# Tensor-engine filler matmuls at the start and before the last rows, and a separate finer-grained path for the last chunk

A Trainium2 kernel in raw Bass for eight cores, reviewed for correctness before it was run.

## The reference

~~~python
import numpy as np
import jax
import jax.numpy as jnp
def _softmax(x, axis=-1):
    return jax.nn.softmax(x, axis=axis)
def _gelu(x):
    return jax.nn.gelu(x, approximate=True)
def _silu(x):
    return jax.nn.silu(x)
def _sigmoid(x):
    return jax.nn.sigmoid(x)
def _layernorm(x, axis=-1, eps=1e-5):
    m = jnp.mean(x, axis=axis, keepdims=True)
    v = jnp.var(x, axis=axis, keepdims=True)
    return (x - m) / jnp.sqrt(v + eps)
def _scatter_add(tgt, idx, src, axis=0):
    return tgt.at[idx].add(src)
def _segment_sum(src, seg, n):
    return jax.ops.segment_sum(src, seg, n)
kernel_name = 'mk_seq_postln_d1_jaxref_1024_cd08b8'
def setup_inputs(seed: int = 0):
    np.random.seed(seed)
    _w = jnp.asarray
    def _L0_attn_setup():
        import jax, jax.numpy as jnp
        import numpy as np
        D_MODEL = 1024
        EXPAND = 2
        D_INNER = D_MODEL * EXPAND
        C = 8
        B, T = (4, 2048)
        key = jax.random.key(seed)
        ks = jax.random.split(key, 8)
        x = jax.random.normal(ks[0], (B, T, D_MODEL), jnp.float32)
        a = np.log(1.0 / np.exp(np.log(0.999) / C) - 1.0)
        b = np.log(1.0 / np.exp(np.log(0.9) / C) - 1.0)
        omega = (a + (b - a) * jax.random.uniform(ks[1], (1, 1, D_INNER))).astype(jnp.float32)
        s = 0.02
        Win = (jax.random.normal(ks[2], (2 * D_INNER, D_MODEL)) * s).astype(jnp.float32)
        Wl = (jax.random.normal(ks[3], (D_INNER, D_INNER)) * s).astype(jnp.float32)
        bl = jnp.zeros((D_INNER,), jnp.float32)
        Wv = (jax.random.normal(ks[4], (D_INNER, D_INNER)) * s).astype(jnp.float32)
        bv = jnp.zeros((D_INNER,), jnp.float32)
        Wout = (jax.random.normal(ks[5], (D_MODEL, D_INNER)) * s).astype(jnp.float32)
        return dict(x=x, omega=omega, Win=Win, Wl=Wl, bl=bl, Wv=Wv, bv=bv, Wout=Wout)
    _L0_attn_in = _L0_attn_setup()
    def _L0_ffn_setup():
        import jax, jax.numpy as jnp
        import numpy as np
        B, S, D_IN, D_OUT = (16, 4096, 1024, 1024)
        ACT_BITS = 8
        QB = float(2 ** (ACT_BITS - 1) - 1)
        key = jax.random.key(seed)
        k1, k2, k3 = jax.random.split(key, 3)
        x = jax.random.normal(k1, (B, S, D_IN), dtype=jnp.float32)
        ternary_weight = jax.random.randint(k2, (D_OUT, D_IN), 0, 3, dtype=jnp.int32)
        bias = jax.random.normal(k3, (D_OUT,), dtype=jnp.float32)
        act_scale = (jnp.max(jnp.abs(x)) / QB).astype(jnp.float32)
        return {'x': x, 'ternary_weight': ternary_weight, 'bias': bias, 'act_scale': act_scale}
    _L0_ffn_in = _L0_ffn_setup()
    _d = {
        "L0_attn_x": _L0_attn_in["x"],
        "L0_attn_omega": _L0_attn_in["omega"],
        "L0_attn_Win": _L0_attn_in["Win"],
        "L0_attn_Wl": _L0_attn_in["Wl"],
        "L0_attn_bl": _L0_attn_in["bl"],
        "L0_attn_Wv": _L0_attn_in["Wv"],
        "L0_attn_bv": _L0_attn_in["bv"],
        "L0_attn_Wout": _L0_attn_in["Wout"],
        "L0_ffn_ternary_weight": _L0_ffn_in["ternary_weight"],
        "L0_ffn_bias": _L0_ffn_in["bias"],
        "L0_ffn_act_scale": _L0_ffn_in["act_scale"],
    }
    _x0 = _d["L0_attn_x"]
    _d["L0_attn_x"] = jax.random.normal(jax.random.fold_in(jax.random.key(seed), 1), (8, 2048, 1024), dtype=_x0.dtype)
    del _x0
    return _d
def reference(L0_attn_x, L0_attn_omega, L0_attn_Win, L0_attn_Wl, L0_attn_bl, L0_attn_Wv, L0_attn_bv, L0_attn_Wout, L0_ffn_ternary_weight, L0_ffn_bias, L0_ffn_act_scale):
    def _L0_attn_ref(x, omega, Win, Wl, bl, Wv, bv, Wout):
        import jax, jax.numpy as jnp
        import numpy as np
        D_MODEL = 1024
        EXPAND = 2
        D_INNER = D_MODEL * EXPAND
        C = 8
        B, T = (4, 2048)
        xz = jnp.einsum('btd,ed->bte', x, Win)
        xi, z = jnp.split(xz, 2, axis=-1)
        log_lam = -C * jax.nn.softplus(omega) * jax.nn.sigmoid(jnp.einsum('bti,ji->btj', xi, Wl) + bl)
        lam = jnp.exp(log_lam)
        v = jnp.einsum('bti,ji->btj', xi, Wv) + bv
        h0 = xi[:, 0]
        def step(h_prev, inp):
            x_t, v_t, lam_t = inp
            vh = jnp.sum(v_t * h_prev, axis=-1, keepdims=True)
            vv = jnp.sum(v_t * v_t, axis=-1, keepdims=True)
            Qh = h_prev - 2.0 * v_t * (vh / vv)
            h = lam_t * Qh + (1.0 - lam_t) * x_t
            return (h, h)
        xs = (jnp.swapaxes(xi[:, 1:], 0, 1), jnp.swapaxes(v[:, 1:], 0, 1), jnp.swapaxes(lam[:, 1:], 0, 1))
        _, hs = jax.lax.scan(step, h0, xs)
        h = jnp.concatenate([h0[:, None], jnp.swapaxes(hs, 0, 1)], axis=1)
        return jnp.einsum('bti,di->btd', jax.nn.silu(z) * h, Wout)
    def _L0_ffn_ref(x, ternary_weight, bias, act_scale):
        import jax, jax.numpy as jnp
        import numpy as np
        B, S, D_IN, D_OUT = (16, 4096, 1024, 1024)
        ACT_BITS = 8
        QB = float(2 ** (ACT_BITS - 1) - 1)
        scale = jnp.maximum(act_scale, 1e-05)
        x_int = jnp.clip(jnp.round(x / scale), -QB, QB)
        x_dq = jnp.nan_to_num(x_int * scale, nan=0.0, posinf=10000.0, neginf=-10000.0)
        w = ternary_weight.astype(jnp.float32) - 1.0
        return jnp.einsum('bsi,oi->bso', x_dq, w) + bias
    x = L0_attn_x
    x = _layernorm(x + _L0_attn_ref(x, L0_attn_omega, L0_attn_Win, L0_attn_Wl, L0_attn_bl, L0_attn_Wv, L0_attn_bv, L0_attn_Wout), axis=-1)
    x = _layernorm(x + _L0_ffn_ref(x, L0_ffn_ternary_weight, L0_ffn_bias, L0_ffn_act_scale), axis=-1)
    return x
~~~

## The kernel before

This version passed the check below.

Parts that the change does not touch are left out, as marked.

~~~python
import numpy as np
import concourse.bass as bass
import concourse.mybir as mybir
from concourse.bass_utils import run_bass_kernel_spmd
F32 = mybir.dt.float32
F32R = mybir.dt.float32r
BF16 = mybir.dt.bfloat16
I32 = mybir.dt.int32
AL = mybir.AluOpType
AF = mybir.ActivationFunctionType
X = mybir.AxisListType.X
ENGS = ("tensor", "vector", "scalar", "gpsimd", "sync")
SEM = {"tensor": "pe", "vector": "dv", "scalar": "ac", "gpsimd": "po"}
D = 1024
N = 2048
T = 2048
L = 128
NIC = N // 128
NDC = D // 128
NCH = T // L
H = 1024
RND = 12582912.0
TB = 512
BASE = 16512
KB = 1024
class Queue:
    def __init__(self):
        self.ops = {e: [] for e in ENGS}
        self.count = {}
        self.seen = {e: {} for e in ENGS}
    def do(self, eng, fn, waits=(), inc=True, sem=None, by=1):
        need = []
        for t in waits:
            if t is None:
                continue
# ... lines 36 to 46 left out
def build():
    nc = bass.Bass("TRN2", target_bir_lowering=False)
    q = Queue()
    def dram(name, shape, dt, kind="Internal"):
        return nc.dram_tensor(name, shape, dt, kind=kind)
# ... lines 52 to 76 left out
    LA = L + 1
    QS = [at("QS%d" % h, [128, H], F32, 196.5 + 4 * h) for h in range(2)]
    PL = at("PL", [128, NIC * NCH], F32, 204.5)
    IDE = at("IDE", [128, 128], F32, 205.5)
    IDB = at("IDB", [128, 128], BF16, 206)
    CSL2 = at("CSL2", [128, 128], F32, 206.25)
    COLS = at("COLS", [128, 3 * NIC], F32, 206.75)
    WOM2 = at("WOM2", [128, NIC], F32, 207)
    WOMN = at("WOMN", [128, NIC], F32, 207.0625)
    ONE = at("ONE", [128, 1], F32, 207.25)
    SCL = at("SCL", [128, 1], F32, 207.28125)
    RSC = at("RSC", [128, 1], F32, 207.3125)
    VVD = at("VVD", [128, 1], F32, 207.34375)
    DVN = at("DVN", [128, 1], F32, 207.375)
    DVP = at("DVP", [128, 1], F32, 207.40625)
    STT = [at("STT%d" % i, [128, 16], F32, 207.4375 + 0.0625 * i) for i in range(2)]
    BL = COLS[:, 0:NIC]
    BV = COLS[:, NIC:2 * NIC]
    WOM = COLS[:, 2 * NIC:3 * NIC]
    XH = [at("XH%d" % i, [128, T], F32R, 8 * i) for i in range(NDC)]
    XL = [at("XL%d" % i, [128, T], F32R, 64 + 8 * i) for i in range(NDC)]
    XRAW = [at("XRAW%d" % i, [128, T], F32, 128 + 8 * i) for i in range(2)]
    XMSK = at("XMSK", [128, T], I32, 144)
    WRAW = [at("WRAW%d" % i, [128, D], F32, 152.25 + 4 * i) for i in range(2)]
    WMSK = at("WMSK", [128, D], I32, 160.25)
    WH = [at("WH%d" % i, [128, D], F32R, 164.25 + 4 * i) for i in range(2)]
    WL = [at("WL%d" % i, [128, D], F32R, 172.25 + 4 * i) for i in range(2)]
    XF = [at("XF%d" % i, [128, T], F32, 180.25 + 8 * i) for i in range(2)]
    ZOUT = at("ZOUT", [128, T], F32, 180.25)
    TS = [at("TS%d" % i, [128, D], F32, 128 + 4 * i) for i in range(2)]
    CO = at("CO", [128, 8 * D], BF16, 136.25)
    GRAW = [at("GRAW%d" % i, [128, 4, TB], F32, kb) for i, kb in enumerate((196.5, 188.5))]
    XC_KB = [128.0625, 0, 64, 16, 80, 32, 96]
    XC = [at("XC%d" % m, [128, NDC * 2 * TB], BF16, XC_KB[m]) for m in range(7)]
    RING = 6
    WC_KB = [144.25, 148.25, 188.5, 152.25, 156.25, 160.25]
    WC = [at("WC%d" % i, [128, 2 * D], BF16, WC_KB[i]) for i in range(RING)]
    G2KB = [[112, 116, 120.03125, 124.0625, 164.25, 56],
            [168.25, 172.25, 176.28125, 180.3125, 184.3125, 60]]
    GT = [[at("G%s%d" % (n, p), [128, 8 * LA if n in ("GE", "RE") else H], F32, G2KB[p][i])
           for i, n in enumerate(("LS", "GE", "RE", "NC", "PS", "V"))]
          for p in range(2)]
    PAT = at("PAT", [128, 8 * LA], BF16, 52)
    ORAW = at("ORAW", [128, D], F32, 192.5)
    OOUT = at("OOUT", [128, 2 * D], BF16, 48)
    WO = [at("WO%d" % i, [128, 2 * D], BF16, (16, 80, 32, 96)[i // 4] + 4 * (i % 4)) for i in range(NIC)]
    WFF = [at("WFF%d" % i, [128, 2 * D], BF16, kb) for i, kb in enumerate((112, 116, 124.0625, 168.25))]
    K = at("K", [128, NIC * L], F32, 128.0625)
    A = [at("A%d" % i, [128, NIC * LA], F32, kb) for i, kb in enumerate((136.0625, 64))]
    M = at("M", [128, NIC * L], F32, 0)
    Z = at("Z", [128, NIC * L], F32, 8)
    MASK = at("MASK", [128, NIC * LA], BF16, 72.0625)
    GHL = [at("GHL%d" % i, [128, 2 * NIC * L], BF16, kb) for i, kb in enumerate((152.25, 144.25))]
    PP = [at("PP%d" % i, [128, 256], F32, 48 + i) for i in range(2)]
    XT = [at("XT%d" % i, [128, 128], F32, 50 + 0.5 * i) for i in range(2)]
    SCG = at("SCG", [128, 128], F32, 51)
    R1 = at("R1", [128, D], F32, 160.25)
    XTM = [at("XTM%d" % i, [128, D], F32, 188.5 + 4 * i) for i in range(2)]
    Y1 = [at("Y1%d" % i, [128, D], F32, kb) for i, kb in enumerate((164.25, 184.3125))]
    OUT = [at("OUT%d" % i, [128, D], F32, kb) for i, kb in enumerate((120.03125, 176.28125))]
    BFN = at("BFN", [128, D], F32, 172.25)
    XNT = at("XNT", [128, D], BF16, 76.125)
    QB = at("QB", [128, D], BF16, 52)
    UB = SCG
    A3 = [a[:, :].rearrange("p (i t) -> p i t", t=LA) for a in A]
    AU = [a[:, :, 1:LA] for a in A3]
    STATE = [a[:, :, 0] for a in A3]
    pb = [nc.alloc_psum_tensor("pb%d" % i, [128, 512], F32) for i in range(8)]
    free = [None] * 8
    def pe(out, lhsT, rhs, start, stop, waits=(), inc=False):
        return q.do("tensor", lambda e: e.matmul(out, lhsT, rhs, start=start, stop=stop),
                    waits, inc)
    def tr(out, src, ident, waits=(), inc=True):
        return q.do("tensor", lambda e: e.transpose(out, src, ident), waits, inc)
    def dve(fn, waits=()):
        return q.do("vector", fn, waits)
    def act(out, src, func, waits=(), bias=None, scale=None):
        kw = {}
        if bias is not None:
            kw["bias"] = bias
        if scale is not None:
            kw["scale"] = scale
        return q.do("scalar", lambda e: e.activation(out, src, func, **kw), waits)
    def dma(dst, src, sem, waits=(), eng="sync"):
        return q.do(eng, lambda e: e.dma_start(dst, src), waits, sem=sem, by=16)
    def tt(out, a, b, op, waits=()):
        return dve(lambda e: e.tensor_tensor(out, a, b, op), waits)
    t_split_free = [None, None]
    t_raw = [None] * NDC
    t_xh = [None] * NDC
    t_xl = [None] * NDC
    t_wraw = {}
    t_wh = {}
    t_wl = {}
    t_wmm = [None] * (2 * NIC)
    def cut(dc):
        n = {0: 4, 1: 2}.get(dc, 1)
        return [slice(i * T // n, (i + 1) * T // n) for i in range(n)]
    def load_x(dc):
        t_raw[dc] = [dma(XRAW[dc % 2][:, c], d_xfm[dc * 128:(dc + 1) * 128, c],
                         "lx%d" % (dc % 2) + (str(i) if dc < 2 else ""),
                         (t_xl[dc - 2][-1],) if dc > 1 else ())
                     for i, c in enumerate(cut(dc))]
    def split_x(dc):
        s = dc % 2
        prev = (t_xh[dc - 1][-1], t_xl[dc - 1][-1]) if dc else ()
        t_xh[dc], t_xl[dc] = [], []
        for c, t_r in zip(cut(dc), t_raw[dc]):
            t_m = dve(lambda e, c=c: e.tensor_scalar(XMSK[:, c], XRAW[s].bitcast(I32)[:, c], -4096,
                                                     None, AL.bitwise_and), (t_r,) + prev)
            msk = XMSK.bitcast(F32)[:, c]
            t_xh[dc].append(act(XH[dc][:, c], msk, AF.Copy, (t_m,)))
            t_xl[dc].append(tt(XL[dc][:, c], XRAW[s][:, c], msk, AL.subtract, (t_m,)))
    WCUT = (slice(0, 128), slice(128, D))
    def load_w(ec, part=None):
        if part is not None:
            c = WCUT[part]
            t_wraw[ec, part] = dma(WRAW[ec % 2][:, c], d_win[EC[ec]][:, c], "lw%d%d" % (ec % 2, part))
        else:
            t_wraw[ec, 0] = dma(WRAW[ec % 2][:, :], d_win[EC[ec]], "lw%d" % (ec % 2), (t_wl[ec - 2, 1],))
    t_mask = ()
    def split_w(ec, part=None):
        nonlocal t_mask
        s = ec % 2
        c = slice(0, D) if part is None else WCUT[part]
        k = part or 0
        done = t_wmm[ec - 2] if ec > 1 else None
        t_m = dve(lambda e: e.tensor_scalar(WMSK[:, c], WRAW[s].bitcast(I32)[:, c], -4096, None,
                                            AL.bitwise_and), (t_wraw[ec, k],) + t_mask)
        msk = WMSK.bitcast(F32)[:, c]
        t_wh[ec, k] = act(WH[s][:, c], msk, AF.Copy, (t_m, done))
        t_wl[ec, k] = tt(WL[s][:, c], WRAW[s][:, c], msk, AL.subtract, (t_m, done))
        t_mask = (t_wh[ec, k], t_wl[ec, k])
        t_wh[ec, 1], t_wl[ec, 1] = t_mask
    def mm_in(ec, dc):
# ... lines 212 to 215 left out
        wl = WL[s][:, dc * 128:(dc + 1) * 128]
        n = len(t_xh[dc])
        tok = None
        for i, (lhs, rhs, tw, tx) in enumerate(((wh, XH, t_wh[ec, k], t_xh[dc]),
                                                (wh, XL, None, t_xl[dc]),
                                                (wl, XH, t_wl[ec, k], None))):
# ... lines 222 to 228 left out
    EC = [p // 2 + 8 * (p % 2) for p in range(NIC)] + list(range(NIC, 2 * NIC))
# ... lines 230 to 257 left out
    XSUM = ((2, 0, AL.subtract), (1, 3, AL.subtract), (0, 3, AL.add), (3, None, None),
            (0, None, None), (2, 3, AL.add), (0, 1, AL.add))
    WSUM = ((3, None, None), (0, None, None), (0, 3, AL.add), (0, 1, AL.add),
# ... lines 261 to 306 left out
    WJOBS = [(jc, kind, half) for jc in range(8) for kind in range(2) for half in range(2)]
# ... lines 308 to 330 left out
    t_old = None
    def prep_load(job, ws=()):
        nonlocal t_old
        raw = ORAW[:, :] if job < NIC else ORAW.bitcast(I32)[:, :]
        src = d_wo[job] if job < NIC else d_wf[(job - NIC) * 128:(job - NIC + 1) * 128, :]
        t_old = dma(raw, src, "lo", (t_ocv,) + ws)
    def prep_split(job, ws=()):
        nonlocal t_ocv
        if job < NIC:
# ... lines 340 to 342 left out
        else:
            raw = ORAW.bitcast(I32)[:, :]
            t_ocv = dve(lambda e: e.tensor_scalar_add(OOUT[:, 0:D], raw, -1.0), (t_old, t_ost))
    def prep_store(job):
        nonlocal t_ost
        if job < NIC:
# ... lines 349 to 351 left out
    QUADS = [(h, jc, kind) for h in range(2) for jc in range(8) for kind in range(2)]
    NQ = len(QUADS)
# ... lines 354 to 367 left out
    t_sg = [None, None]
    def bank(qi, m):
        return (7 * qi + m) % 8 if qi < NQ - 1 else 1 + m % 5
    def load_xc(h, m, part):
# ... lines 372 to 422 left out
    def evac_quad(qi, m):
# ... lines 424 to 433 left out
        if qi < 2:
            old = [(t_in_pe,) + t_zfree] * 2
        def last(out, sc, ws):
            return dve(lambda e: e.scalar_tensor_tensor(out, ps, sc, out, AL.add, AL.add),
                       (tok, t_con) + ws)
# ... lines 439 to 472 left out
    def forget(qi, p):
# ... lines 474 to 479 left out
        old = tuple(t_gst[p]) + tuple(t_val[p]) + ((t_in_pe,) + t_zfree if qi < 2 else ())
        t = act(gps[:, :], gps[:, :], AF.Sigmoid, ws)
        sc, sn = WOM2[:, jc:jc + 1], WOMN[:, jc:jc + 1]
        t_ls = act(gls[:, :], gps[:, :], AF.Exp, (t, t_wom) + old, scale=sc)
        t_ge = act(ge[:, :, 1:LA], c3(gps), AF.Exp, (t,), scale=sc)
        t_re = act(re[:, :, 1:LA], c3(gps), AF.Exp, (t,), scale=sn)
        yield
        if h == 0:
            t_ls = dve(lambda e: e.memset(gls[:, 0:1], 0.0), (t_ls,))
        t_n = dve(lambda e: e.scalar_tensor_tensor(gnc[:, :], gls[:, :], -1.0, gnc[:, :],
                                                   AL.add, AL.mult), (t_ls, t_xn[p]))
        t_z = dve(lambda e: e.memset(c3(gls)[:, :, 0], 0.0), (t_ls, t_n))
        t_g0 = dve(lambda e: e.memset(ge[:, :, 0], 0.0), old)
        t_r0 = dve(lambda e: e.memset(re[:, :, 0], 0.0), old)
        yield
        t_ge = dve(lambda e: e.tensor_tensor_scan(gge[:, :], gge[:, :], PAT[:, :], 0.0,
                                                  AL.mult, AL.add), (t_g0, t_ge, t_pat))
        yield
        t_re = dve(lambda e: e.tensor_tensor_scan(gre[:, :], gre[:, :], PAT[:, :], 0.0,
                                                  AL.mult, AL.add), (t_r0, t_re))
        yield
        t_p = dve(lambda e: e.tensor_tensor_scan(gps[:, 1:H], gls[:, 0:H - 1], gnc[:, 0:H - 1], 0.0,
                                                 AL.mult, AL.subtract), (t_z, t_n, t_ge, t_re))
        t_p0 = dve(lambda e: e.memset(c3(gps)[:, :, 0], 0.0), (t_p,))
        t_m = dve(lambda e: e.scalar_tensor_tensor(c3(gnc), c3(gnc), -1.0, re[:, :, 1:LA],
                                                   AL.mult, AL.mult), (t_p, t_re))
        pl = PL[:, jc * NCH + 8 * h:jc * NCH + 8 * h + 8]
        t_pl = dve(lambda e: e.tensor_copy(pl, ge[:, :, L]), (t_ge,))
        toks[p] = [t_ge, t_re, t_p, t_p0, t_m]
    def values(qi, p):
# ... lines 510 to 514 left out
        t_ge, t_re, t_p, t_p0, t_m = toks[p]
        t_g = tt(c3(gls), c3(gls), ge[:, :, 1:LA], AL.mult, (t_ge, t_gz[p]))
        if j == 0:
            t_qs[h] = tt(QS[h][:, :], gv[:, :], gps[:, :], AL.mult, ws + (t_p0,) + t_gr_free[0])
            t_gfree[p] = t_qs[h]
        else:
            t_q = tt(gps[:, :], gv[:, :], gps[:, :], AL.mult, ws + (t_p0,))
            t_gfree[p] = t_qs[h] = tt(QS[h][:, :], QS[h][:, :], gps[:, :], AL.add, (t_q, t_qs[h]))
        yield
        t_k = tt(ge[:, :, 0:L], c3(gv), ge[:, :, 0:L], AL.mult, ws + (t_ge, t_g, t_pl))
        yield
        t_a = tt(c3(gv), c3(gv), re[:, :, 0:L], AL.mult, (t_re, t_k, t_m, t_gfree[p]))
        t_val[p] = (t_k, t_a, t_m, t_g)
    def put(names, p, qi):
        h, jc, _ = QUADS[qi]
        cs = slice(8 * h, 8 * h + 8)
        gls, gge, gre, gnc, gps, gv = GT[p]
        for n in names:
            i = "kamg".index(n)
            src = (c3(gge, LA)[:, :, 0:L], c3(gv), c3(gnc), c3(gls))[i]
            tok = toks[p][4] if n == "m" else t_val[p][i]
            t_gst[p][i] = dma((d_k, d_a, d_m, d_g)[i][cs, :, jc + 8 * p, :].rearrange("c p t -> p c t"),
                              src, "s%s%d" % (n, p), (tok,))
        if jc == 7:
            t_gall[h] += [t_gst[p]["kamg".index(n)] for n in names]
    def v3(buf):
        return buf[:, :].rearrange("p (c t) -> p c t", t=L)
    def early():
        for g in range(3):
            load_wc(g)
        load_xc(0, 0, 0)
        load_xc(0, 0, 1)
    t_one = dve(lambda e: e.memset(ONE[:, :], 1.0))
    act(VVD[:, :], ONE[:, :], AF.Copy, (t_one,))
    load_w(0, 0)
    load_x(0)
    load_w(1, 0)
    load_w(0, 1)
    load_w(1, 1)
    load_x(1)
    dma(COLS[:, :], d_cols[:, :], "lc")
    dma(SCL[:, :], d_sc[:, :], "lc")
    dma(IDE[:, :], c_id[:, :], "lc")
    t_con = dma(CSL2[:, :], c_sl2[:, :], "lc")
    split_w(0, 0)
    split_x(0)
    split_w(1, 0)
    split_w(0, 1)
    split_w(1, 1)
    for dc in range(NDC):
        if dc:
            split_x(dc)
        if dc + 2 < NDC:
            load_x(dc + 2)
        for ec in range(2):
            t_wmm[ec] = mm_in(ec, dc)
        if dc == 3:
            load_w(2)
            load_w(3)
    t_e = act(WOM2[:, :], WOM, AF.Exp, (t_con,))
    t_e = act(WOM2[:, :], WOM2[:, :], AF.Ln, (t_e,), bias=1.0)
    t_e = dve(lambda e: e.tensor_scalar_mul(WOM2[:, :], WOM2[:, :], -8.0), (t_e,))
    t_wom = dve(lambda e: e.tensor_scalar_mul(WOMN[:, :], WOM2[:, :], -1.0), (t_e,))
    t_c = dve(lambda e: e.tensor_copy(IDB[:, :], IDE[:, :]), (t_con,))
    t_c = dve(lambda e: e.tensor_scalar_max(SCL[:, :], SCL[:, :], 1e-5), (t_con,))
    t_con2 = dve(lambda e: e.reciprocal(RSC[:, :], SCL[:, :]), (t_c,))
    WAT = {p: 1 for p in (3, 5, 6, 7, 9, 10, 11, 13, 14, 15, 16, 17, 19, 23, 27, 29)}
    WAT.update({p: 2 for p in (18, 20, 21, 22, 24, 25, 26, 28)})
    BUFS = [0 if n < 12 else 1 - n % 2 for n in range(32)]
    wdone = 0
    def more_loads(p):
        nonlocal wload
        while wload < min(32, wdone + 2):
            b = BUFS[wload]
            if b in BUFS[wdone:wload] or (b and p <= NIC):
# ... lines 590 to 595 left out
    for p in range(2, 2 * NIC):
# ... lines 597 to 611 left out
        t_dc = []
        for dc in range(NDC):
            t_wmm[p] = mm_in(p, dc)
            t_dc.append(t_wmm[p])
    t_dcl = t_dc
    t_in_pe = t_wmm[2 * NIC - 1]
    t_ld = {}
    t_use = {}
    old = ()
    def load_c(name, c, ws=()):
        dst, src = {"K": (v3(K), d_k), "A": (AU[c % 2], d_a), "M": (v3(M), d_m), "Z": (v3(Z), d_g)}[name]
        t_ld[name, c] = dma(dst, src[c], "c" + name + (str(c % 2) if name == "A" else ""),
                            ws + (tuple(t_gall[1]) if c == 8 else ()))
# ... lines 625 to 638 left out
    def gram(c):
# ... lines 640 to 646 left out
        qs = QS[c // 8][:, (c % 8) * L:(c % 8 + 1) * L]
        t_use["A", c] = pe(ps[:, 0:1], qs, ONE[:, :], not c, True, (t_qs[c // 8], t_con2), inc=True)
        if c + 1 < NCH:
            load_c("K", c + 1, (t_use["A", c],))
    def chain_prep(c):
        ps = pb[7][:, 1:LA]
        t = tt(SCG[:, :], ps, IDE[:, :], AL.mult,
               (t_use["A", c], t_gam.get(c - 1), t_ost))
        t = dve(lambda e: e.reduce_sum(VVD[:, :], SCG[:, :], X), (t,))
        t = dve(lambda e: e.reciprocal(DVN[:, :], VVD[:, :]), (t,))
        t_s = dve(lambda e: e.scalar_tensor_tensor(PP[0][:, 0:128], ps, DVN[:, :], CSL2[:, :],
                                                   AL.mult, AL.mult), (t, chain.get("xm"), t_con))
        t = dve(lambda e: e.tensor_scalar_mul(DVP[:, :], DVN[:, :], -2.0), (t,))
        t_ub[c] = dve(lambda e: e.tensor_scalar(UB[:, :], pb[7][:, 0:1].broadcast_to([128, 128]),
                                                DVP[:, :], None, AL.mult), (t,))
        chain.update(s=t_s, c=c, g=t_ub[c])
    def chain_step(k):
        nonlocal t_free6
        c = chain["c"]
        xm = pb[7][:, 256:384]
        if k == 0:
            t = tr(pb[6][:, 128:256], PP[0][:, 0:128], IDE[:, :], (chain["s"], t_free6) + free[6])
            t_a = act(PP[0][:, 128:256], pb[6][:, 128:256], AF.Copy, (t, chain.get("sq")))
            t_x = tt(XT[1][:, :], pb[6][:, 128:256], IDE[:, :], AL.add, (t_a, t_gam.get(c - 1)))
            chain.update(pp=t_a, x=t_x, fr6=(t_x,))
            return
        if k <= 6:
            src, dst = PP[(k - 1) % 2], PP[k % 2]
            ws = (chain["pp"], chain["s"]) + tuple(chain["fr6"])
            n = 256 if k < 6 else 128
            t = pe(pb[6][:, 0:128], src[:, 128:256], src[:, 0:128], True, True, ws, inc=True)
            if k < 6:
                t = pe(pb[6][:, 128:256], src[:, 0:128], src[:, 128:256], True, True, (), inc=True)
            t_new = act(dst[:, 0:n], pb[6][:, 0:n], AF.Copy, (t, chain.get("xm")))
        if k >= 2:
            src = PP[(k - 1) % 2]
            xa, xb = XT[(k - 1) % 2], XT[k % 2]
            t_m = pe(xm, src[:, 0:128], xa[:, :], True, True,
                     (chain["pp"], chain["x"], chain["g"]), inc=True)
            t_x = tt(xb[:, :], xm, xa[:, :], AL.add, (t_m,))
            chain.update(x=t_x, xm=t_m)
        if k <= 6:
# ... lines 689 to 692 left out
    XFIN = XT[1]
    def gamma(c):
        t_gam[c] = pe(pb[7][:, 384:512], UB[:, :], XFIN[:, :], True, True,
                      (t_ub[c], t_xt[c], t_use.get(("e", c - 1))), inc=True)
    def no_state():
        nonlocal t_state, t_mask
        t_state = dve(lambda e: e.memset(STATE[0], 0.0), (t_xcmm[0], t_wcmm[7 * NQ - 7]))
        t_mask = dve(lambda e: e.memset(MASK[:, :], 1.0), (t_xcmm[2],))
        t_mask = dve(lambda e: e.memset(MASK[:, :].rearrange("p (i t) -> p i t", t=LA)[:, :, 0], 0.0),
                     (t_mask,))
    def scan(c):
        nonlocal t_state
        a, au = A[c % 2], AU[c % 2]
        g = pb[7][:, 384:512].unsqueeze(1).broadcast_to([128, NIC, L])
        t_e = t_use["e", c] = tt(au, au, g, AL.mult, (t_gam[c], t_ld["A", c], t_use["A", c]))
        t_e = t_use["M", c] = tt(au, au, v3(M), AL.add, (t_e, t_ld["M", c]))
        t_use["S", c] = dve(lambda e: e.tensor_tensor_scan(
            a[:, :], MASK[:, :], a[:, :], 0.0, AL.mult, AL.add), (t_e, t_state, t_mask))
        if c + 1 < NCH:
            pl = PL[:, :].rearrange("p (i c) -> p i c", c=NCH)[:, :, c]
            t_state = tt(STATE[(c + 1) % 2], pl, AU[c % 2][:, :, L - 1], AL.mult,
                         (t_use["S", c], t_use.get(("Z", c - 1)), t_pl) + ((t_xcmm[2],) if c < 1 else ()))
            load_c("M", c + 1, (t_use["M", c],))
    def gated(c):
        gh, gl = GHL[c % 2][:, 0:N], GHL[c % 2][:, N:2 * N]
        ws = (t_wcmm[7 * NQ - 1],) if c < 2 else (t_use["G", c - 2],)
        def first():
            t_use["Z", c] = tt(v3(Z), AU[c % 2], v3(Z), AL.mult,
                               (t_use["S", c], t_state, t_ld["Z", c]))
            t_use["GH", c] = act(gh, Z[:, :], AF.Copy, (t_use["Z", c],) + ws)
            if c + 2 < NCH:
                load_c("A", c + 2, (t_use["Z", c],))
        def part(i):
            cs = slice(i * H, (i + 1) * H)
            t_use["GL", c, i] = tt(gl[:, cs], Z[:, cs], gh[:, cs], AL.subtract, (t_use["GH", c],) + ws)
            if i and c + 1 < NCH:
                load_c("Z", c + 1, (t_use["GL", c, 0], t_use["GL", c, 1]))
        return first, lambda: part(0), lambda: part(1)
    def mm_out(c, ic):
        parts = [(ic, 0, 0), (ic, 0, D)] + ([(0, N, 0)] if ic == 1 else []) + ([(ic, N, 0)] if ic else [])
        tok = None
        for i, (b, lo, off) in enumerate(parts):
            ws = ()
            if i == 0:
                ws = (t_wo[ic],) + ((t_use["GH", c], t_use.get(("EV", c - 1))) + free[2] + free[3]
                                    if ic == 0 else ())
            elif lo and b % 8 == 0:
                ws = (t_use["GL", c, b // 8],)
            last = ic == NIC - 1 and i == len(parts) - 1
            for dg in range(2):
                tok = pe(pb[2 + dg][:, :], GHL[c % 2][:, lo + b * L:lo + (b + 1) * L],
                         WO[b][:, off + dg * 512:off + (dg + 1) * 512],
                         ic == 0 and i == 0, last, ws if dg == 0 else (), inc=last and dg == 1)
        if ic == NIC - 1:
            t_use["G", c] = tok
    def evac_out(c):
        for dg in range(2):
            t_use["EV", c] = act(R1[:, dg * 512:(dg + 1) * 512], pb[2 + dg][:, :], AF.Copy,
                                 (t_use["G", c], t_use.get(("QB", c - 1)), t_wcmm[7 * NQ - 1]))
    def norm(src, out, slot, tok, ws=()):
        st = STT[slot]
        box = []
        def stats():
            dve(lambda e: e.bn_stats(st[:, 0:6], src[:, 0:512]), (tok(),))
            t = dve(lambda e: e.bn_stats(st[:, 6:12], src[:, 512:1024]))
            t = dve(lambda e: e.bn_aggr(st[:, 12:14], st[:, 0:12]), (t,))
            t = dve(lambda e: e.tensor_scalar_add(st[:, 13:14], st[:, 13:14], 1e-5), (t,))
            box.append(act(st[:, 14:15], st[:, 13:14], AF.Sqrt, (t,)))
        def apply():
            t = dve(lambda e: e.reciprocal(st[:, 15:16], st[:, 14:15]), (box[0],))
            return dve(lambda e: e.tensor_scalar(out, src[:, :], st[:, 12:13], st[:, 15:16],
                                                 AL.subtract, AL.mult), (t,) + ws)
        return stats, apply
    def first_norm(c):
        y = Y1[c % 2][:, :]
        stats, apply = norm(R1, y, 0, lambda: t_use["R1", c],
                            (t_use.get(("YU", c - 2)),) + (tuple(t_gfree) if c < 2 else ()))
        def resid():
            t_use["R1", c] = tt(R1[:, :], R1[:, :], XTM[c % 2][:, :], AL.add,
                                (t_use["EV", c], t_xtm[c]))
            if 1 < c + 2 < NCH:
                load_xtm(c + 2)
        def second():
            t_use["Y", c] = apply()
            t_use["q", c] = dve(lambda e: e.tensor_scalar(R1[:, :], y, RSC[:, :], 127.0,
                                                          AL.mult, AL.min), (t_use["Y", c], t_con2))
        def third():
            t = dve(lambda e: e.tensor_scalar(R1[:, :], R1[:, :], -127.0, RND, AL.max, AL.add),
                    (t_use["q", c],))
            t_use["QB", c] = dve(lambda e: e.tensor_scalar_add(QB[:, :], R1[:, :], -RND),
                                 (t, t_use.get(("TR", c - 1))) + (tuple(t_val[1]) if c < 1 else ()))
        return resid, stats, second, third
    def turn(c):
        pt = pb[4].bitcast(BF16)
        t = None
        for k in range(NDC):
            t = tr(pt[:, k * 128:(k + 1) * 128], QB[:, k * 128:(k + 1) * 128], IDB[:, :],
                   (t_use["QB", c], t_use.get(("XN", c - 1)), t_con2) + free[4] if k == 0 else (),
                   inc=k == NDC - 1)
        t_use["TR", c] = t
        t_use["XN", c] = act(XNT[:, :], pt[:, :], AF.Copy,
                                 (t, t_use.get(("F", c - 1)), t_xcmm[2]))
    def mm_ffn(c):
        for k in range(NDC):
            for oh in range(2):
                t = pe(pb[oh][:, :], XNT[:, k * 128:(k + 1) * 128],
                       WFF[k // 2][:, k % 2 * D + oh * 512:k % 2 * D + (oh + 1) * 512],
                       k == 0, k == NDC - 1, (t_use["XN", c], t_wff, t_use.get(("FE", c - 1))) + free[0] + free[1]
                       if k == 0 and oh == 0 else (), inc=(k == NDC - 1 and oh == 1))
        t_use["F", c] = t
    def second_norm(c):
        o = OUT[c % 2]
        def first():
            for oh in range(2):
                cs = slice(oh * 512, (oh + 1) * 512)
                t = dve(lambda e, cs=cs, oh=oh: e.scalar_tensor_tensor(
                    o[:, cs], pb[oh][:, :], SCL[:, :], BFN[:, cs], AL.mult, AL.add),
                    (t_use["F", c], t_bfn, t_use.get(("ST", c - 2))) + (tuple(t_val[c]) if c < 2 else ()))
            t_use["FE", c] = t
        def second():
            t_use["YU", c] = tt(o[:, :], o[:, :], Y1[c % 2][:, :], AL.add,
                                (t_use["FE", c], t_use["Y", c]))
        stats, apply = norm(o, o[:, :], 1, lambda: t_use["YU", c])
        def last():
            t_use["ST", c] = dma(d_out[c * L:(c + 1) * L, :], o[:, :], "out%d" % (c % 2),
                                 (apply(),))
        return first, second, stats, last
    for g in range(3, RING):
        load_wc(g)
    for m in range(1, 4):
        for part in range(2):
            load_xc(0, m, part)
    t_pat = dve(lambda e: e.memset(PAT[:, :], 0.0), (t_in_pe,))
    t_pat = dve(lambda e: e.memset(c3(PAT, LA)[:, :, 0], 1.0), (t_pat,))
    evac_in(2 * NIC - 1)
    for b in range(8):
        free[b] = (free[b],)
    toks = [None, None]
    def finish(gen):
        for _ in gen:
            pass
    def pieces(gen, count):
        return [lambda: next(gen, None) for _ in range(count)]
    jobs = []
    def job():
        if jobs:
            jobs.pop(0)()
    def last_hooks(m, ic):
        if m == 3 and ic == 0:
# ... lines 842 to 848 left out
        if at == 16:
            gamma(0)
            scan(0)
    PREP = {qi: k for k, qi in enumerate([qi for qi in range(2, 28) if qi not in (15, 16)])}
    for qi, (h, jc, kind) in enumerate(QUADS):
        final = qi == NQ - 1
        for m in range(7):
# ... lines 856 to 862 left out
            k = PREP.get(qi)
            if k is not None and m == 2:
                if k:
                    prep_store(k - 1)
                else:
                    prep_load(0, (t_in_pe,) + t_gr_free[1])
            if k is not None and m == 4:
                prep_split(k, (t_in_pe,) + t_gr_free[1] if k == 0 else ())
            if k is not None and m == 6 and k + 1 < NIC + NDC:
                prep_load(k + 1)
            if qi == 28 and m == 2:
                prep_store(NIC + NDC - 1)
            late = 2 if qi == NQ // 2 else 0
            if kind == 0 and qi and m in (1 + late, 3 + late):
                put("kga", m // 2 - late // 2, qi - 1)
            if kind == 0 and m in (4 + late // 2, 5 + late // 2):
                load_xn(qi, m - 4 - late // 2)
            if kind and not final and m in (1, 3):
                put("m", m // 2, qi - 1)
                load_z(qi, m // 2)
            if qi == NQ // 2 - 1:
                load_xc(1, m, 0)
                load_xc(1, m, 1)
            if m >= 5 and not final:
                finish((values if kind else forget)(qi, m - 5))
            if final and m == 0:
                load_c("K", 0, tuple(t_gall[0]) + (t_xcmm[0],))
                load_c("A", 0, (t_wcmm[7 * NQ - 7],))
            if final and m == 1:
                load_c("M", 0, (t_xcmm[1],))
                load_c("Z", 0, (t_xcmm[1],))
            if final and m == 2:
                load_c("A", 1, (t_xcmm[2],))
                load_z(qi, 0)
                load_z(qi, 1)
            if final and m >= 3:
                for ic in range(4):
                    load_wo(4 * (m - 3) + ic)
    t_in_gates = t_quad[NQ - 1, 6]
    vals = [values(NQ - 1, p) for p in range(2)]
    for p in range(2):
        jobs += pieces(vals[p], 3)
    load_xtm(0)
    load_xtm(1)
    for c in range(NCH + 2):
        live, ahead = c < NCH, c + 1 < NCH
        late, jobs = jobs, []
        if live:
            g1, g2, g3 = gated(c)
            g1()
            jobs = [g3]
        if c == 0:
            jobs += late
        else:
            for f in late:
                f()
        if live:
            g2()
        if 0 <= c - 2 < NCH:
            mm_ffn(c - 2)
        if ahead:
            gram(c + 1)
            chain_prep(c + 1)
        if c == 1:
            put("gkm", 0, NQ - 1)
            put("gk", 1, NQ - 1)
            t_old = tuple(t_gst[0]) + tuple(t_gst[1])
            t_bfn = dma(BFN[:, :], d_bf[:, :], "lbf", t_old)
            for i in range(4):
                t_wff = dma(WFF[i][:, :].rearrange("p (k n) -> p k n", k=2),
                            d_wfs[i * 2:(i + 1) * 2].rearrange("k p n -> p k n"), "lwf", (t_ost,) + t_old)
        if c == 2:
            put("a", 0, NQ - 1)
            put("ma", 1, NQ - 1)
        if 0 <= c - 1 < NCH:
            jobs += first_norm(c - 1)
        if 0 <= c - 2 < NCH:
            jobs += second_norm(c - 2)
        keep = 0 if c < 2 else 2 if ahead else 4
        for ic in range(NIC):
            if live:
                mm_out(c, ic)
            if ahead and 1 <= ic < 9:
                chain_step(ic - 1)
            if ic >= 1 and len(jobs) > keep:
                job()
            if ic == 9:
                while len(jobs) > keep:
                    job()
                if ahead:
                    gamma(c + 1)
                    scan(c + 1)
            if ic == 13 and 0 <= c - 1 < NCH:
                turn(c - 1)
                while jobs and not ahead:
                    job()
        if live:
            evac_out(c)
    while jobs:
        job()
    q.do("sync", lambda e: e.nop(), (t_use["ST", NCH - 2], t_use["ST", NCH - 1]), inc=False)
    sems = {s: nc.alloc_semaphore(s) for s in sorted(q.count)}
    with nc.Block() as blk:
        def run(eng):
            def body(e):
                for fn, need, s, by in q.ops[eng]:
                    for n, v in need:
                        e.wait_ge(sems[n], v)
                    ins = fn(e)
                    if s is not None:
                        ins.then_inc(sems[s], by)
            return body
        blk.tensor(run("tensor"))
        blk.vector(run("vector"))
        blk.scalar(run("scalar"))
        blk.sync(run("sync"))
    return nc
def host_layout(inputs):
    x = np.asarray(inputs["L0_attn_x"], np.float32)
    Win = np.asarray(inputs["L0_attn_Win"], np.float32)
    Wl = np.asarray(inputs["L0_attn_Wl"], np.float32)
    bl = np.asarray(inputs["L0_attn_bl"], np.float32)
# ... lines 985 to 1020 left out
~~~

## The change

The change aims to shorten the start and the tail of the kernel. Sixteen filler matmuls over a zeroed buffer raise the tensor engine's clock while the first loads are in flight, and twenty more keep it warm while the last normalisation runs. The last chunk gets its own code, in which gating, output projection, layer norm, quantisation, transposes, feed-forward and the store all work in halves, so that each engine starts on one half while another finishes the other. The bias is added into `Y1` ahead of time so that the final evacuation is one operation per half.

~~~diff
--- before.py
+++ after.py
@@ -147,8 +147,11 @@
         return q.do("tensor", lambda e: e.matmul(out, lhsT, rhs, start=start, stop=stop),
                     waits, inc)
     def tr(out, src, ident, waits=(), inc=True):
         return q.do("tensor", lambda e: e.transpose(out, src, ident), waits, inc)
+    def keep_busy(bank, src, n, waits=()):
+        for _ in range(n):
+            pe(bank[:, :], src[:, 0:128], src[:, 128:640], True, True, waits)
     def dve(fn, waits=()):
         return q.do("vector", fn, waits)
     def act(out, src, func, waits=(), bias=None, scale=None):
         kw = {}
@@ -545,8 +548,9 @@
         load_xc(0, 0, 0)
         load_xc(0, 0, 1)
     t_one = dve(lambda e: e.memset(ONE[:, :], 1.0))
     act(VVD[:, :], ONE[:, :], AF.Copy, (t_one,))
+    keep_busy(pb[7], CO, 16, (dve(lambda e: e.memset(CO[:, 0:640], 0.0)),))
     load_w(0, 0)
     load_x(0)
     load_w(1, 0)
     load_w(0, 1)
@@ -716,8 +720,17 @@
     def gated(c):
         gh, gl = GHL[c % 2][:, 0:N], GHL[c % 2][:, N:2 * N]
         ws = (t_wcmm[7 * NQ - 1],) if c < 2 else (t_use["G", c - 2],)
         def first():
+            if c == NCH - 1:
+                for i in range(2):
+                    b = slice(i * NIC // 2, (i + 1) * NIC // 2)
+                    cs = slice(i * H, (i + 1) * H)
+                    t_use["Z", c] = tt(v3(Z)[:, b], AU[c % 2][:, b], v3(Z)[:, b], AL.mult,
+                                       (t_use["S", c], t_ld["Z", c]))
+                    t_use["GH", c, i] = act(gh[:, cs], Z[:, cs], AF.Copy, (t_use["Z", c],) + ws)
+                t_use["GH", c] = t_use["GH", c, 1]
+                return
             t_use["Z", c] = tt(v3(Z), AU[c % 2], v3(Z), AL.mult,
                                (t_use["S", c], t_state, t_ld["Z", c]))
             t_use["GH", c] = act(gh, Z[:, :], AF.Copy, (t_use["Z", c],) + ws)
             if c + 2 < NCH:
@@ -744,8 +757,85 @@
                          WO[b][:, off + dg * 512:off + (dg + 1) * 512],
                          ic == 0 and i == 0, last, ws if dg == 0 else (), inc=last and dg == 1)
         if ic == NIC - 1:
             t_use["G", c] = tok
+    def mm_out_last(c):
+        for dg in range(2):
+            for ic in range(NIC):
+                parts = [(ic, 0, 0), (ic, 0, D)] + ([(0, N, 0)] if ic == 1 else []) + ([(ic, N, 0)] if ic else [])
+                for i, (b, lo, off) in enumerate(parts):
+                    ws = ()
+                    if dg == 0 and i == 0:
+                        ws = (t_wo[ic],)
+                        if ic % 8 == 0:
+                            ws += (t_use["GH", c, ic // 8],)
+                        if ic == 0:
+                            ws += (t_use["EV", c - 1],)
+                    elif dg == 0 and lo and b % 8 == 0:
+                        ws = (t_use["GL", c, b // 8],)
+                    last = ic == NIC - 1 and i == len(parts) - 1
+                    t = pe(pb[2 + dg][:, :], GHL[c % 2][:, lo + b * L:lo + (b + 1) * L],
+                           WO[b][:, off + dg * 512:off + (dg + 1) * 512],
+                           ic == 0 and i == 0, last, ws, inc=last)
+                yield
+            t_use["G", c, dg] = t
+    def last_rows(c):
+        st = STT[0]
+        y = Y1[c % 2]
+        hs = [slice(0, 512), slice(512, D)]
+        def resid(i):
+            t = tt(R1[:, hs[i]], pb[2 + i][:, :], XTM[c % 2][:, hs[i]], AL.add,
+                   (t_use["G", c, i], t_xtm[c], t_use["QB", c - 1]))
+            t_use["R1", c, i] = t
+            t_use["BS", c, i] = dve(lambda e: e.bn_stats(st[:, 6 * i:6 * i + 6], R1[:, hs[i]]), (t,))
+        def rest():
+            t = dve(lambda e: e.bn_aggr(st[:, 12:14], st[:, 0:12]), (t_use["BS", c, 0], t_use["BS", c, 1]))
+            t = dve(lambda e: e.tensor_scalar_add(st[:, 13:14], st[:, 13:14], 1e-5), (t,))
+            t = act(st[:, 14:15], st[:, 13:14], AF.Sqrt, (t,))
+            t_r = dve(lambda e: e.reciprocal(st[:, 15:16], st[:, 14:15]), (t,))
+            pt = pb[4].bitcast(BF16)
+            for i in range(2):
+                h = hs[i]
+                t_y = dve(lambda e, h=h: e.tensor_scalar(y[:, h], R1[:, h], st[:, 12:13], st[:, 15:16],
+                                                         AL.subtract, AL.mult), (t_r, t_use["YU", c - 2]))
+                t = dve(lambda e, h=h: e.tensor_scalar(R1[:, h], y[:, h], RSC[:, :], 127.0,
+                                                       AL.mult, AL.min), (t_y, t_con2))
+                t = dve(lambda e, h=h: e.tensor_scalar(R1[:, h], R1[:, h], -127.0, RND, AL.max, AL.add), (t,))
+                t = dve(lambda e, h=h: e.tensor_scalar_add(QB[:, h], R1[:, h], -RND),
+                        (t, t_use["TR", c - 1]))
+                for k in range(4 * i, 4 * i + 4):
+                    t_t = tr(pt[:, k * 128:(k + 1) * 128], QB[:, k * 128:(k + 1) * 128], IDB[:, :],
+                             (t, t_use["XN", c - 1]) + ((t_use["XN", c, 0],) if i else ()), inc=k % 4 == 3)
+                t_use["XN", c, i] = act(XNT[:, h], pt[:, h], AF.Copy, (t_t, t_use["F", c - 1]))
+                t_use["Y", c, i] = tt(y[:, h], y[:, h], BFN[:, h], AL.add, (t,))
+        return resid, rest
+    def mm_ffn_last(c):
+        for i in range(2):
+            for oh in range(2):
+                for k in range(4 * i, 4 * i + 4):
+                    t = pe(pb[oh][:, :], XNT[:, k * 128:(k + 1) * 128],
+                           WFF[k // 2][:, k % 2 * D + oh * 512:k % 2 * D + (oh + 1) * 512],
+                           k == 0, k == NDC - 1, (t_use["XN", c, i], t_use["FE", c - 1]) if k % 4 == 0 else (),
+                           inc=k == NDC - 1)
+                if i:
+                    t_use["F", c, oh] = t
+    def last_out(c):
+        o, st = OUT[c % 2], STT[1]
+        for i in range(2):
+            h = slice(i * 512, (i + 1) * 512)
+            t = dve(lambda e, h=h, i=i: e.scalar_tensor_tensor(
+                o[:, h], pb[i][:, :], SCL[:, :], Y1[c % 2][:, h], AL.mult, AL.add),
+                (t_use["F", c, i], t_use["Y", c, i], t_use["ST", c - 2]))
+            t = dve(lambda e, h=h, i=i: e.bn_stats(st[:, 6 * i:6 * i + 6], o[:, h]), (t,))
+        t = dve(lambda e: e.bn_aggr(st[:, 12:14], st[:, 0:12]), (t,))
+        t = dve(lambda e: e.tensor_scalar_add(st[:, 13:14], st[:, 13:14], 1e-5), (t,))
+        t = act(st[:, 14:15], st[:, 13:14], AF.Sqrt, (t,))
+        t_r = dve(lambda e: e.reciprocal(st[:, 15:16], st[:, 14:15]), (t,))
+        for i in range(2):
+            h = slice(i * 512, (i + 1) * 512)
+            t = dve(lambda e, h=h: e.tensor_scalar(o[:, h], o[:, h], st[:, 12:13], st[:, 15:16],
+                                                   AL.subtract, AL.mult), (t_r,))
+            t_use["ST", c] = dma(d_out[c * L:(c + 1) * L, h], o[:, h], "out%d" % (c % 2), (t,))
     def evac_out(c):
         for dg in range(2):
             t_use["EV", c] = act(R1[:, dg * 512:(dg + 1) * 512], pb[2 + dg][:, :], AF.Copy,
                                  (t_use["G", c], t_use.get(("QB", c - 1)), t_wcmm[7 * NQ - 1]))
@@ -813,10 +903,11 @@
             t_use["YU", c] = tt(o[:, :], o[:, :], Y1[c % 2][:, :], AL.add,
                                 (t_use["FE", c], t_use["Y", c]))
         stats, apply = norm(o, o[:, :], 1, lambda: t_use["YU", c])
         def last():
+            t_use["NO", c] = apply()
             t_use["ST", c] = dma(d_out[c * L:(c + 1) * L, :], o[:, :], "out%d" % (c % 2),
-                                 (apply(),))
+                                 (t_use["NO", c],))
         return first, second, stats, last
     for g in range(3, RING):
         load_wc(g)
     for m in range(1, 4):
@@ -903,23 +994,21 @@
     for p in range(2):
         jobs += pieces(vals[p], 3)
     load_xtm(0)
     load_xtm(1)
-    for c in range(NCH + 2):
-        live, ahead = c < NCH, c + 1 < NCH
+    for c in range(NCH):
+        ahead = c + 1 < NCH
         late, jobs = jobs, []
-        if live:
-            g1, g2, g3 = gated(c)
-            g1()
-            jobs = [g3]
+        g1, g2, g3 = gated(c)
+        g1()
+        jobs = [g3]
         if c == 0:
             jobs += late
         else:
             for f in late:
                 f()
-        if live:
-            g2()
-        if 0 <= c - 2 < NCH:
+        g2()
+        if c >= 2:
             mm_ffn(c - 2)
         if ahead:
             gram(c + 1)
             chain_prep(c + 1)
@@ -933,34 +1022,54 @@
                             d_wfs[i * 2:(i + 1) * 2].rearrange("k p n -> p k n"), "lwf", (t_ost,) + t_old)
         if c == 2:
             put("a", 0, NQ - 1)
             put("ma", 1, NQ - 1)
-        if 0 <= c - 1 < NCH:
+        if c >= 1:
             jobs += first_norm(c - 1)
-        if 0 <= c - 2 < NCH:
+        if c >= 2:
             jobs += second_norm(c - 2)
-        keep = 0 if c < 2 else 2 if ahead else 4
+        if not ahead:
+            break
+        keep = 0 if c < 2 else 2
         for ic in range(NIC):
-            if live:
-                mm_out(c, ic)
-            if ahead and 1 <= ic < 9:
+            mm_out(c, ic)
+            if 1 <= ic < 9:
                 chain_step(ic - 1)
             if ic >= 1 and len(jobs) > keep:
                 job()
             if ic == 9:
                 while len(jobs) > keep:
                     job()
-                if ahead:
-                    gamma(c + 1)
-                    scan(c + 1)
-            if ic == 13 and 0 <= c - 1 < NCH:
+                gamma(c + 1)
+                scan(c + 1)
+            if ic == 13 and c >= 1:
                 turn(c - 1)
-                while jobs and not ahead:
-                    job()
-        if live:
-            evac_out(c)
+        evac_out(c)
+    c = NCH - 1
+    resid, rest = last_rows(c)
+    blocks = mm_out_last(c)
+    for n in range(2 * NIC):
+        next(blocks)
+        if n and n % 2 == 0 and jobs:
+            job()
+        if n == NIC:
+            turn(c - 1)
+        if n == NIC + 1:
+            while jobs:
+                job()
+        if n == NIC + 2:
+            resid(0)
+        if n == NIC + 4:
+            mm_ffn(c - 1)
+            jobs += second_norm(c - 1)
+    next(blocks, None)
     while jobs:
         job()
+    resid(1)
+    keep_busy(pb[5], WO[0], 20)
+    rest()
+    mm_ffn_last(c)
+    last_out(c)
     q.do("sync", lambda e: e.nop(), (t_use["ST", NCH - 2], t_use["ST", NCH - 1]), inc=False)
     sems = {s: nc.alloc_semaphore(s) for s in sorted(q.count)}
     with nc.Block() as blk:
         def run(eng):
~~~

## The check

The check is the build for the chip, then a run in the instruction-level simulator with its race detector on. The run must end, and the outputs must be finite and agree with the reference within bounds. The ways it can end:

A. it passes
B. a data race: two accesses to the same memory (SBUF, PSUM or DRAM) that nothing orders, a PSUM bank conflict among them
C. a semaphore race: a wait that different increments can meet, or an increment or clear that is not ordered with a wait and can change what the wait sees
D. deadlock or hang: instructions wait on each other for ever, whether the build finds the cycle, the simulator stops, or the run times out
E. NaN or inf turns up in an output or on the way
F. wrong values: finite, but they differ from the reference by more than the check allows
G. a read of memory that was never written or still holds another tile's data, or an access out of bounds
H. the build refuses the kernel: no space, an operand or instruction that the hardware rules do not allow, or a check of the builder such as low-precision accumulation
I. the chip stops the program with an error

## The review, before the run

**Opening filler (least trusted).** `keep_busy(pb[7], CO, 16, (dve(lambda e: e.memset(CO[:, 0:640], 0.0)),))` makes DVE write `CO[:, 0:640]`, and PE then reads it sixteen times. The PE reads wait for the memset, and 128 + 512 columns fit the 640 that were set, so nothing uninitialised is read.

The address is the trouble. `CO` is at 136.25 KB, and 640 bf16 are 1.25 KB, so the filler uses 136.25 to 137.5 KB. `XRAW` is placed by `128 + 8 * i` with 8 KB each, so `XRAW[1]` covers 136 to 144 KB. `cut(1)` gives two slices of 4 KB, and the first, 136 to 140 KB, contains the whole filler region.

`load_x(1)` writes that slice a few lines later. Its waits are `(t_xl[dc - 2][-1],) if dc > 1 else ()`, which is empty for dc = 1. Everything earlier on the sync queue (`load_w(0, 0)`, `load_x(0)`, `load_w(1, 0)`, `load_w(0, 1)`, `load_w(1, 1)`) also waits for nothing. So no semaphore orders the DMA write after the DVE memset or after the PE reads.

The reads are long as well. By the Trainium skill's tensor-engine page, a cold 512-column matmul takes about 427 ns, so sixteen take about 6.8 µs. That can plausibly overlap the arrival of the load. A memset landing late would also zero part of x. The filler was given a buffer meant for a later phase, and the early loads were not told.

**pb[7] at the start.** The filler results are never read. Later PE writes to the bank follow in program order, and readers wait for those later matmuls.

**Last gating.** The halves cover blocks 0–7 and 8–15. `mm_out_last` waits for `t_use["GH", c, ic // 8]` at ic 0 and 8. `GL` half 0 is made by `g2()` before the loop. Half 1 is made by `g3` at n = 2 and first used at n = 8. Safe.

**Output banks.** pb[2] and pb[3] are written after `EV` of chunk 14, and that token covers both halves. `G[c, 0]` is set when the generator resumes at n = 16, before `resid(0)` at n = 18. `G[c, 1]` is set by the extra `next(blocks, None)`. Safe.

**Job order.** `QB` 14 exists at n = 10 and `turn(14)` runs at n = 16. `ST` 13 is issued by n = 17, `mm_ffn(14)` at n = 20, and its four second-norm jobs run at n = 22 to 28. Every key read later exists.

**R1, Y1, STT.** `resid` waits for `QB` of chunk 14. The y write waits for `YU` of chunk 13. Reuse of the statistics tiles is DVE after DVE, with explicit waits.

**pb[4] and XNT.** The second four transposes wait for `XN[c, 0]`, so PE does not write the bank while ACT reads it. XNT is overwritten only after `F` of chunk 14.

**Last feed-forward.** Each bank starts at k = 0 and ends at k = 7. `FE` of chunk 14 frees both banks, and `F[c, oh]` gates each read.

**Final filler.** `WO[0]` is loaded and is only read. pb[5]'s last evacuation precedes DVE results on which PE has already waited.

**Output stores.** Two DMAs add 32 to `out1`, and the final token is the second's total. The wait on `ST` 13 precedes both issues. Safe.

**Numerics.** Adding `BFN` to `Y1` before `pb * SCL` only reorders fp32 sums. Clipping and rounding are unchanged.

Chances: A 7%, B 86%, C 1%, D 1%, E 2%, F 1%, G 1%, H 1%, I 0%.

Forecast: B.

## The result

The version failed with a data race.

~~~text
RaceCondition: Single-core race (core 0)
WRITE(XRAW1_77) without proper synchronization with prior op READ(CO_91) which is PE instruction #16, but this WRITE is only synchronized with PE instructions through #0. The current op is SDMA packets on HWDGE queue of SP (qSPDynamicHW) engines 0,1,2,3,4,5,6,7,8,9,10,11,12,13,14,15 (#8 on engine 0).
Prior Instruction I-184 :  PE Matmult out=[dt.float32@pb7_set:[[512, 128], [1, 512]]] in=[dt.bfloat16@CO_91_set+128:[[8192, 128], [1, 512]], dt.bfloat16@CO_91_set:[[8192, 128], [1, 128]]] start_tensor_calc=True stop_tensor_calc=True tile_size=(128, 128) tile_position=(0, 0) 
Current Instruction I-18817 :  SP DMACopy out=[dt.float32@XRAW1_77_set:[[2048, 128], [1, 1024]]] in=[dt.float32@x_fm_set+262144:[[2048, 128], [1, 1024]]] queue=qSPDynamicHW mode=Copy oob_is_err=True cce_op=AluOpType.bypass single_packet=False ant_dge_precooked=True  update:S[lx10]+=16
~~~

## The repair

A later version passed the same check. Against the failing version:

~~~diff
--- before.py
+++ after.py
@@ -71,18 +71,19 @@
     d_wos = dram("wos", [NIC, 128, 2 * D], BF16)
     d_wfs = dram("wfs", [NDC, 128, D], BF16)
     c_id = nc.inline_tensor(np.eye(128, dtype=np.float32), "c_ident")
     c_sl2 = nc.inline_tensor(np.tril(np.full((128, 128), -2.0, np.float32), -1), "c_sl2")
     def at(name, shape, dt, kb):
         return nc.alloc_sbuf_tensor_at(name, shape, dt, offset=BASE + int(kb * KB))
     LA = L + 1
     QS = [at("QS%d" % h, [128, H], F32, 196.5 + 4 * h) for h in range(2)]
     PL = at("PL", [128, NIC * NCH], F32, 204.5)
+    NIL = at("NIL", [128, 512], BF16, 204.5)
     IDE = at("IDE", [128, 128], F32, 205.5)
     IDB = at("IDB", [128, 128], BF16, 206)
     CSL2 = at("CSL2", [128, 128], F32, 206.25)
     COLS = at("COLS", [128, 3 * NIC], F32, 206.75)
     WOM2 = at("WOM2", [128, NIC], F32, 207)
     WOMN = at("WOMN", [128, NIC], F32, 207.0625)
     ONE = at("ONE", [128, 1], F32, 207.25)
     SCL = at("SCL", [128, 1], F32, 207.28125)
     RSC = at("RSC", [128, 1], F32, 207.3125)
@@ -144,19 +145,19 @@
     pb = [nc.alloc_psum_tensor("pb%d" % i, [128, 512], F32) for i in range(8)]
     free = [None] * 8
     def pe(out, lhsT, rhs, start, stop, waits=(), inc=False):
         return q.do("tensor", lambda e: e.matmul(out, lhsT, rhs, start=start, stop=stop),
                     waits, inc)
     def tr(out, src, ident, waits=(), inc=True):
         return q.do("tensor", lambda e: e.transpose(out, src, ident), waits, inc)
     def keep_busy(bank, src, n, waits=()):
         for _ in range(n):
-            pe(bank[:, :], src[:, 0:128], src[:, 128:640], True, True, waits)
+            pe(bank[:, 0:384], src[:, 0:128], src[:, 128:512], True, True, waits)
     def dve(fn, waits=()):
         return q.do("vector", fn, waits)
     def act(out, src, func, waits=(), bias=None, scale=None):
         kw = {}
         if bias is not None:
             kw["bias"] = bias
         if scale is not None:
             kw["scale"] = scale
         return q.do("scalar", lambda e: e.activation(out, src, func, **kw), waits)
@@ -543,19 +544,19 @@
     def v3(buf):
         return buf[:, :].rearrange("p (c t) -> p c t", t=L)
     def early():
         for g in range(3):
             load_wc(g)
         load_xc(0, 0, 0)
         load_xc(0, 0, 1)
     t_one = dve(lambda e: e.memset(ONE[:, :], 1.0))
     act(VVD[:, :], ONE[:, :], AF.Copy, (t_one,))
-    keep_busy(pb[7], CO, 16, (dve(lambda e: e.memset(CO[:, 0:640], 0.0)),))
+    keep_busy(pb[7], NIL, 20, (dve(lambda e: e.memset(NIL[:, :], 0.0)),))
     load_w(0, 0)
     load_x(0)
     load_w(1, 0)
     load_w(0, 1)
     load_w(1, 1)
     load_x(1)
     dma(COLS[:, :], d_cols[:, :], "lc")
     dma(SCL[:, :], d_sc[:, :], "lc")
     dma(IDE[:, :], c_id[:, :], "lc")
@@ -1059,19 +1060,19 @@
         if n == NIC + 2:
             resid(0)
         if n == NIC + 4:
             mm_ffn(c - 1)
             jobs += second_norm(c - 1)
     next(blocks, None)
     while jobs:
         job()
     resid(1)
-    keep_busy(pb[5], WO[0], 20)
+    keep_busy(pb[5], WO[0], 26)
     rest()
     mm_ffn_last(c)
     last_out(c)
     q.do("sync", lambda e: e.nop(), (t_use["ST", NCH - 2], t_use["ST", NCH - 1]), inc=False)
     sems = {s: nc.alloc_semaphore(s) for s in sorted(q.count)}
     with nc.Block() as blk:
         def run(eng):
             def body(e):
                 for fn, need, s, by in q.ops[eng]:
~~~

## Which parts matter

Each of these was run through the same check:

- only the part of the repair at lines 80 to 80 (from `IDE = at("IDE", [128, 128], F32, 205.5)`) of the failing version: failed with a data race, as before
- only the part of the repair at lines 153 to 153 (from `pe(bank[:, :], src[:, 0:128], src[:, 128:640], True, True, waits)`) of the failing version: failed with a data race, as before
- only the part of the repair at lines 1068 to 1068 (from `keep_busy(pb[5], WO[0], 20)`) of the failing version: failed with a data race, as before
- the repair without its part at lines 153 to 153 (from `pe(bank[:, :], src[:, 0:128], src[:, 128:640], True, True, waits)`) of the failing version: was refused by the build ("IndexError: slice (Some(128), Some(640), None) for dimension 1 is out of range [0, 512] for [128, 512] /   line 1125, in kernel: nc = build() /   line 553, in build: keep_busy(pb[7], NIL, 20, (dve(lambda e: e.memset(NIL[:, :], 0.0)),))")
- the repair without its part at lines 552 to 552 (from `keep_busy(pb[7], CO, 16, (dve(lambda e: e.memset(CO[:, 0:640], 0.0)),)`) of the failing version: failed with a data race, as before
- the repair without its part at lines 1068 to 1068 (from `keep_busy(pb[5], WO[0], 20)`) of the failing version: passed the check

## Why

**The fault.** The opening filler borrows memory that an early load also owns. The line is `keep_busy(pb[7], CO, 16, (dve(lambda e: e.memset(CO[:, 0:640], 0.0)),))`. `CO` is placed at 136.25 KB, and 640 bf16 elements take 1.25 KB, so the memset and the filler use 136.25 to 137.5 KB of each partition.

`XRAW` is placed by `128 + 8 * i`, so `XRAW[1]` covers 136 to 144 KB. `cut(1)` splits it into two slices of 1024 fp32 columns, 4 KB each. The first, 136 to 140 KB, holds the whole filler region, which lies over `XRAW[1]` columns 64 to 383.

**How the message comes about.** Each filler matmul reads `CO[:, 0:128]` and `CO[:, 128:640]`. The tool's prior instruction shows those two operands, with output in `pb7`. It is named as PE instruction #16. The printed code issues no earlier PE instruction, so by that count it is the last of the sixteen.

The current instruction is a DMA on the SP queue that writes 128 × 1024 elements of `XRAW1` and updates `lx10`. That is `load_x(1)`, slice 0: the name is "lx", then 1, then "0", and the source offset 262144 is 128 × 2048.

Its waits are `(t_xl[dc - 2][-1],) if dc > 1 else ()`, empty for dc = 1. The loads queued before it wait for nothing either. Hence the write "is only synchronized with PE instructions through #0". Nothing orders it after the DVE memset either; the tool named only the PE read.

**What removes it.** Three lines act together. `NIL = at("NIL", [128, 512], BF16, 204.5)` makes a 1 KB buffer at 204.5 to 205.5 KB. The call then becomes `keep_busy(pb[7], NIL, 20, ...)` with a memset of `NIL`. The matmul is narrowed to `bank[:, 0:384]` and `src[:, 128:512]`, so that it fits 512 columns.

The part runs support this; the repair without its `NIL` line was not run. The `NIL` line alone still races, since nobody uses it. The narrower matmul alone still races, since `CO[:, 0:512]` lies in the same slice. The repair without the new call races. The repair without the narrower matmul is refused with an IndexError, 640 against 512.

The change from 20 to 26 in the final filler has nothing to do with the fault: alone it still races, and the repair without it passed. The opening count of 20 instead of 16 was not run apart from the buffer change; no part of the fault depends on it.

**Cure or silence.** It is a cure. `NIL` shares its bytes exactly with `PL` (256 fp32, also 1 KB), and the printed write to `PL` comes much later: `t_pl` waits for `t_ge`, which waits for `t_pat`. That token starts from a memset waiting on `t_in_pe`, a PE token from the last input matmuls. PE completes matmuls in program order, so the filler has read `NIL` by then. Giving `load_x(1)` a wait on the last filler matmul should also order the accesses, but could delay the load (not run).

**Not settled.** The simulator stopped at the first report, so the failing version's values were never compared. The tail code stayed the same in the passing version apart from the width and count of its filler, which supports that path.

## On a chip

The overlap is real on a chip too: the load can land while the filler, about 6.8 µs long if all of it runs at the cold rate on the Trainium skill's tensor-engine page and shorter once the clock rises, still reads those bytes. By the code, nothing printed reads the filler's results from `pb[7]`, so that read alone should not harm the output; a DVE memset landing after the load would zero part of x, but it is DVE's second printed instruction, so that order looks unlikely, though nothing excludes it. No chip run is shown.

## The review in hindsight

The review was right, in both letter and place. The deciding step was to turn two placements into byte ranges: "`XRAW[1]` covers 136 to 144 KB", against 136.25 to 137.5 KB for the filler. It then looked up the waits of the load that writes there: "empty for dc = 1".

It went on to check the earlier sync-queue loads for an indirect wait and found none. That closed the last way in which the DMA could have been ordered behind PE, and the tool's "through #0" says the same.

It put the DVE memset and the PE reads side by side as conflicts. The tool reported only the PE read. The tail, where most of the new lines are, was closed point by point, and the passing version keeps it nearly unchanged.

## What to carry to other kernels

When a kernel places buffers by hand, a new use of an old buffer must be checked by byte range against every buffer live at that moment, not by name. For warm-up work put at the very start, list the first loads and their waits: a load that waits for nothing may write while the warm-up still reads. Results that nobody reads do not excuse the operands, whose reads still need an order against the next writer. For a scratch buffer, check that the next writer of its bytes waits, directly or through other tokens, for a completion on the reading engine that cannot come before those reads are done.
